# A change to a kernel

A Trainium2 kernel in raw Bass. Each change is traced through the code before it is run; then its result is given, and at the end why.

## The inputs

From the reference program:

~~~python
kernel_name = 'mk_seq_preln_d1_jaxref_r8_f87ca2'
~~~

The reference program's inputs, by name, type and shape:

~~~text
L0_attn_x: float32 [8, 256, 128]
L0_attn_W1q: float32 [128, 128]
L0_attn_b1q: float32 [128]
L0_attn_W2q: float32 [128, 128]
L0_attn_b2q: float32 [128]
L0_attn_W1k: float32 [128, 128]
L0_attn_b1k: float32 [128]
L0_attn_W2k: float32 [128, 128]
L0_attn_b2k: float32 [128]
L0_attn_W1v: float32 [128, 128]
L0_attn_b1v: float32 [128]
L0_attn_W2v: float32 [128, 128]
L0_attn_b2v: float32 [128]
L0_attn_ln_w: float32 [128]
L0_attn_ln_b: float32 [128]
L0_ffn_gamma_x: float32 [128]
L0_ffn_gamma_slot: float32 [128]
L0_ffn_slot_embeds: float32 [8, 64, 128]
L0_ffn_w1: float32 [128, 512]
L0_ffn_w2: float32 [512, 128]
~~~

## The kernel

This version passes the check below. Parts that the changes do not touch are left out, as marked.

~~~python
from contextlib import ExitStack
import concourse.bass as bass
from concourse import mybir
F32 = mybir.dt.float32
F32R = mybir.dt.float32r
ALU = mybir.AluOpType
ACT = mybir.ActivationFunctionType
AX = mybir.AxisListType
LN_EPS = 1e-5
RMS_EPS = 1e-12
HI, LO = 0, 1
ATTN, ROUTE, EXPERT = range(3)
def build(nc, x, W1q, b1q, W2q, b2q, W1k, b1k, W2k, b2k, W1v, b1v, W2v, b2v, ln_w, ln_b,
          gamma_x, gamma_slot, slot_embeds, w1, w2, out):
    B, T, C = x.shape
    P = 128
    NT = T // P
    E = slot_embeds.shape[0] * slot_embeds.shape[1]
    NE = E // P
    HID = w1.shape[1]
    NH = HID // P
    NG = 2
    GH = NH // NG
    assert C == P and NT == 2 and NE == 4 and NH == 4
    inv_scale = 1.0 / float((C * T) ** 0.5)
    SW = T + P
    X_GROUPS = [(0, 1), (1, 3), (3, 5), (5, B)]
# ... lines 28 to 30 left out
    with ctx:
        def sb(name, shape, dt=F32):
            return ctx.enter_context(nc.sbuf_tensor(name, [P] + list(shape), dt))
        def sem(name):
            return ctx.enter_context(nc.semaphore(name))
# ... lines 36 to 53 left out
        slotT_s = sb("slotT_s", [2, E], F32R)
        w1_raw = sb("w1_raw", [HID])
        w1_s = sb("w1_s", [2, HID], F32R)
        w2_raw = sb("w2_raw", [NH, C])
        w2_s = sb("w2_s", [2, NH, C], F32R)
        ident = sb("ident", [P])
        mask = sb("mask", [SW])
        minus_half = sb("minus_half", [B * NT])
        gelu_warm = sb("gelu_warm", [1])
        x_bst = sb("x_bst", [B, NT, 6])
        x_mv = sb("x_mv", [B, NT, 2])
        x_ve = sb("x_ve", [B * NT])
        x_rs = sb("x_rs", [B * NT])
# ... lines 67 to 86 left out
        z_cur = sb("z_cur", [NT, C])
        x1_all = sb("x1_all", [B, NT, C])
        z_all = sb("z_all", [B, NT, C])
        zT_all = sb("zT_all", [B, 2, T], F32R)
        slots_all = sb("slots_all", [B, 2, E], F32R)
        CT_all = sb("CT_all", [B, NE, T])
        ZC_all = sb("ZC_all", [B, NT])
        rZC_all = sb("rZC_all", [B, NT])
        z_st = sb("z_st", [NT, C])
        zT_st = sb("zT_st", [2, T], F32R)
        nmC = sb("nmC", [NT])
        nmD = sb("nmD", [NE])
        ZD = sb("ZD", [NE])
        rZD = sb("rZD", [NE])
        Cx = sb("Cx", [NT, E])
        Dx = sb("Dx", [NE, T])
        Dn = sb("Dn", [NE, T])
        D_sb = sb("D_sb", [NT, E])
        CT_st = sb("CT_st", [NE, T])
        h_f = sb("h_f", [NG, GH, E])
        h_hi = sb("h_hi", [NG, GH, E], F32R)
        h_lo = sb("h_lo", [NG, GH, E], F32R)
        PT_sb = sb("PT_sb", [E])
        P_sb = sb("P_sb", [NE, C])
        out_sb = sb("out_sb", [NT, C])
        ps = ctx.enter_context(nc.psum_tensor("ps", [P, 8, 512], F32))
        xT_ps = ps[:, 0, 0:T]
        hqk_ps = ps[:, 1, :].rearrange("p (m t) -> p m t", m=2)
        hv_ps = ps[:, 2, 0:T]
        qk_ps = ps[:, 3, :].rearrange("p (m t) -> p m t", m=2)
        v_ps = ps[:, 4, 0:NT * C].rearrange("p (t c) -> p t c", t=NT)
        s_ps = ps[:, 5, 0:SW]
        a_ps = ps[:, 6, 0:NT * C].rearrange("p (t c) -> p t c", t=NT)
        zT_ps = ps[:, 7, 0:T]
        slotT_ps = ps[:, 0, :]
        L_ps = ps[:, 1:3, :]
        LT_ps = ps[:, 3:5, :].rearrange("p k (e t) -> p (k e) t", e=2)
        D_ps = ps[:, 5:7, :]
        CT_ps = ps[:, 5:7, :].rearrange("p k (e t) -> p (k e) t", e=2)
        slots_ps = ps[:, 0, :]
        h_ps = [ps[:, 3:5, :], ps[:, 1:3, :]]
        PT_ps = ps[:, 7, :]
        P_ps = ps[:, 5, :].rearrange("p (e c) -> p e c", e=NE)
        out_ps = ps[:, 6, 0:NT * C].rearrange("p (t c) -> p t c", t=NT)
        ld_x = [sem(f"ld_x{g}") for g in range(len(X_GROUPS))]
        ld_W1, ld_W2, ld_b1, ld_b2, ld_rows, ld_slot, ld_w = (
            sem("ld_W1"), sem("ld_W2"), sem("ld_b1"), sem("ld_b2"), sem("ld_rows"), sem("ld_slot"),
            sem("ld_w"))
        ident_set, mask_set, half_set, gelu_warmed = (
            sem("ident_set"), sem("mask_set"), sem("half_set"), sem("gelu_warmed"))
# ... lines 137 to 148 left out
        xb_ready, x1_ready = sem("xb_ready"), sem("x1_ready")
        z_stats, z_moments, z_u_set, z_w_set, z_rstd, z_ready = (
            sem("z_stats"), sem("z_moments"), sem("z_u_set"), sem("z_w_set"), sem("z_rstd"), sem("z_ready"))
        x1_saved, z_saved = sem("x1_saved"), sem("z_saved")
        z_turned, zT_hi, zT_lo = sem("z_turned"), sem("zT_hi"), sem("zT_lo")
        z_staged, zT_staged = sem("z_staged"), sem("zT_staged")
        LT_mm, L_mm, D_max, C_max = sem("LT_mm"), sem("L_mm"), sem("D_max"), sem("C_max")
        D_exp, C_exp, ZD_inv, ZC_inv, Dn_ready = (
            sem("D_exp"), sem("C_exp"), sem("ZD_inv"), sem("ZC_inv"), sem("Dn_ready"))
        D_turned, D_ready, C_turned, CT_ready = sem("D_turned"), sem("D_ready"), sem("C_turned"), sem("CT_ready")
        slots_mm, slots_hi, slots_lo = sem("slots_mm"), sem("slots_hi"), sem("slots_lo")
        CT_staged = sem("CT_staged")
        h_mm, h_ready, h_hi_ready, h_lo_ready, PT_mm = (
            sem("h_mm"), sem("h_ready"), sem("h_hi_ready"), sem("h_lo_ready"), sem("PT_mm"))
        PT_ready, P_turned, P_ready, out_mm, out_ready = (
            sem("PT_ready"), sem("P_turned"), sem("P_ready"), sem("out_mm"), sem("out_ready"))
        out_stored = sem("out_stored")
        block = ctx.enter_context(nc.Block())
        SCHEDULE = [(ATTN, -1, 4), (ATTN, 4, B - 1), (ATTN, B - 1, B + 1), (ROUTE, -1, 0), (ATTN, B + 1, B + 2),
                    (ROUTE, 0, 1), (ATTN, B + 2, B + 3), (ROUTE, 1, 2), (ROUTE, 2, B - 2),
                    (ROUTE, B - 2, B - 1), (EXPERT, -1, 0), (ROUTE, B - 1, B), (EXPERT, 0, 2),
                    (EXPERT, 2, B - 1), (EXPERT, B - 1, B + 1)]
        LOOPS = [(ATTN, 4, B - 1), (ROUTE, 2, B - 2), (EXPERT, 2, B - 1)]
        def run(eng, phases, before):
            for part in SCHEDULE:
                phase, k0, k1 = part
                stages = phases[phase]
                if part in LOOPS:
                    before.get((phase, k0), lambda: None)()
                    if not stages:
                        continue
                    offsets = [o for o, _ in stages]
                    with eng.Fori(k0, k1) as k:
                        at = {o: in_register(eng, k + o, k0 + o, k1 - 1 + o) for o in range(min(offsets), max(offsets) + 2)}
                        for o, stage in stages:
                            stage(at[o], at[o + 1])
                else:
                    for k in range(k0, k1):
                        before.get((phase, k), lambda: None)()
                        for o, stage in stages:
                            if 0 <= k + o < B:
                                stage(k + o, k + o + 1)
        def in_register(eng, value, least, most):
            return eng.snap(eng.to_reg(value), min_val=least, max_val=most)
        def last_batch(b):
            return isinstance(b, int) and b == B - 1
        def freed(eng, semaphore, count):
            if not (isinstance(count, int) and count <= 0):
                eng.wait_ge(semaphore, count)
        def own_instruction(eng):
            eng.wait_ge(half_set, 1)
        @block.sync
        def _(sp):
# ... lines 202 to 215 left out
            def save_x1(b, n):
                own_instruction(sp)
                sp.wait_ge(x1_ready, n)
                sp.dma_start(x1_all[:, b], x1_cur[:, :, :]).then_inc(x1_saved, 16)
            def save_z(b, n):
                own_instruction(sp)
                sp.wait_ge(z_ready, n)
                sp.dma_start(z_all[:, b], z_cur[:, :, :]).then_inc(z_saved, 16)
            def stage_zT(b, n):
                own_instruction(sp)
                sp.wait_ge(zT_hi, n)
                sp.wait_ge(zT_lo, n)
                freed(sp, L_mm, b)
                sp.dma_start(zT_st[:, :, :].bitcast(F32), zT_all[:, b].bitcast(F32)).then_inc(zT_staged, 16)
            def stage_z(b, n):
                landed = 16 * n if isinstance(n, int) else in_register(sp, 16 * n, 16, 16 * B)
                own_instruction(sp)
                sp.wait_ge(z_saved, landed)
                freed(sp, slots_mm, b)
                sp.dma_start(z_st[:, :, :], z_all[:, b]).then_inc(z_staged, 16)
            def stage_CT(b, n):
                if last_batch(b):
                    return
                own_instruction(sp)
                sp.wait_ge(CT_ready, n)
                freed(sp, out_mm, b)
                sp.dma_start(CT_st[:, :, :], CT_all[:, b]).then_inc(CT_staged, 16)
            def store(b, n):
                own_instruction(sp)
                sp.wait_ge(out_ready, n)
                sp.dma_start(out_v[:, b], out_sb[:, :, :]).then_inc(out_stored, 16)
            run(sp, [[(-2, save_x1), (-2, save_z)], [(0, stage_z), (2, stage_zT)], [(0, stage_CT), (-1, store)]],
                {(ATTN, B - 1): lambda: stage_zT(0, 1)})
            sp.wait_ge(out_stored, 16 * B)
        @block.gpsimd
        def _(pool):
            nc.gpsimd.memset(minus_half[:, :], -0.5).then_inc(half_set, 1)
            nc.gpsimd.memset(ident[:, :], 0.0).then_inc(ident_set, 1)
            nc.gpsimd.memset(mask[:, :], inv_scale).then_inc(mask_set, 1)
            pool.wait_ge(ident_set, 1)
            nc.gpsimd.affine_select(out=ident[:, :], in_=ident[:, :], compare_op=ALU.not_equal, fill=1.0,
                                    base=0, pattern=[[-1, P]], channel_multiplier=1).then_inc(ident_set, 1)
            for row, b in ((b2v_row, b2v), (lnw_row, ln_w)):
                pool.dma_start(row[:, :], b.partition_broadcast(P)).then_inc(ld_rows, 16)
            def load_slots():
                pool.dma_start(slot_raw[:, :, :],
                               slot_embeds.rearrange("e t c -> (e t) c").rearrange("(k p) c -> p k c", p=P)
                               ).then_inc(ld_slot, 16)
                pool.dma_start(gx_col[:, :], gamma_x[:, None]).then_inc(ld_slot, 16)
                pool.dma_start(gs_col[:, :], gamma_slot[:, None]).then_inc(ld_slot, 16)
            def mask_triangles():
                pool.wait_ge(mask_set, 1)
                for c0 in (0, T):
                    tri = mask[:, c0:c0 + P]
                    nc.gpsimd.affine_select(out=tri, in_=tri, compare_op=ALU.is_ge, fill=0.0, base=0,
                                            pattern=[[1, P]], channel_multiplier=-1).then_inc(mask_set, 1)
            def x_rsqrt(g):
                b0, b1 = X_GROUPS[g]
                cols = slice(b0 * NT, b1 * NT)
                pool.wait_ge(half_set, 1)
                pool.wait_ge(x_moments, g + 1)
                nc.gpsimd.tensor_scalar(x_ve[:, cols], x_mv[:, b0:b1, :, 1].rearrange("p b t -> p (b t)"),
                                        LN_EPS, 1.0, ALU.add, ALU.mult).then_inc(x_eps, 1)
                pool.wait_ge(x_eps, g + 1)
                nc.gpsimd.tensor_tensor(x_rs[:, cols], x_ve[:, cols], minus_half[:, 0:(b1 - b0) * NT], ALU.pow
                                        ).then_inc(x_rstd, 1)
            def slot_rsqrt():
                pool.wait_ge(slot_ms_set, 1)
                nc.gpsimd.tensor_tensor(slot_r[:, :], slot_ms[:, :], minus_half[:, 0:NE], ALU.pow
                                        ).then_inc(slot_r_set, 1)
            def experts_rest(i, w_s, w_raw):
                pool.wait_ge(w_hi, i + 1)
                nc.gpsimd.tensor_tensor(w_s[:, LO], w_raw, w_s[:, HI].bitcast(F32), ALU.subtract).then_inc(w_lo, 1)
            def x_plus_bias(b, n):
                freed(pool, x1_ready, b)
                nc.gpsimd.tensor_tensor(xb[:, :, :], x_sb[:, b],
                                        lnb_row[:, :].unsqueeze(1).to_broadcast([P, NT, C]), ALU.add
                                        ).then_inc(xb_ready, 1)
            def a_rsqrt(b, n):
                own_instruction(pool)
                pool.wait_ge(a_moments, n)
                nc.gpsimd.tensor_scalar(a_ve[:, :], a_mv[:, :, 1], LN_EPS, 1.0, ALU.add, ALU.mult
                                        ).then_inc(a_eps, 1)
                pool.wait_ge(a_eps, n)
                freed(pool, x1_ready, b)
                nc.gpsimd.tensor_tensor(a_rs[:, :], a_ve[:, :], minus_half[:, 0:NT], ALU.pow).then_inc(a_rstd, 1)
            def z_rsqrt(b, n):
                pool.wait_ge(z_w_set, n)
                nc.gpsimd.tensor_tensor(z_rs[:, :], z_w[:, :], minus_half[:, 0:NT], ALU.pow).then_inc(z_rstd, 1)
            def z_normalise(b, n):
                landed = 16 * b if isinstance(b, int) else in_register(pool, 16 * b, 16, 16 * B)
                own_instruction(pool)
                pool.wait_ge(z_rstd, n)
                freed(pool, z_turned, b)
                freed(pool, z_saved, landed)
                for t in range(NT):
                    last = nc.gpsimd.tensor_scalar(z_cur[:, t], x1_cur[:, t], z_nm[:, t:t + 1], z_rs[:, t:t + 1],
                                                   ALU.add, ALU.mult)
                last.then_inc(z_ready, 1)
            def D_normalise(b, n):
                own_instruction(pool)
                pool.wait_ge(ZD_inv, n)
                freed(pool, D_turned, b)
                for e in range(NE):
                    last = nc.gpsimd.tensor_scalar(Dn[:, e], Dx[:, e], rZD[:, e:e + 1], 1.0, ALU.mult, ALU.mult)
                last.then_inc(Dn_ready, 1)
            def before_start():
                x_rsqrt(0)
                pool.dma_start(lnb_row[:, :], ln_b.partition_broadcast(P)).then_inc(ld_rows, 16)
            def before_0():
                x_rsqrt(1)
                mask_triangles()
            def before_1():
                pool.wait_ge(ld_rows, 48)
                load_slots()
                x_rsqrt(2)
            def before_2():
                experts_rest(0, w1_s, w1_raw[:, :])
            def before_3():
                x_rsqrt(3)
                slot_rsqrt()
            run(pool, [[(-1, x_plus_bias), (-2, z_rsqrt), (-2, z_normalise), (-1, a_rsqrt)],
                       [(1, D_normalise)], []],
                {(ATTN, -1): before_start, (ATTN, 0): before_0, (ATTN, 1): before_1, (ATTN, 2): before_2,
                 (ATTN, 3): before_3, (ATTN, B - 1): lambda: experts_rest(1, w2_s, w2_raw[:, :, :])})
        @block.scalar
        def _(act):
            act.wait_ge(half_set, 1)
            nc.scalar.activation(gelu_warm[:, :], minus_half[:, 0:1], ACT.Gelu).then_inc(gelu_warmed, 1)
            def x_group(g):
                act.wait_ge(ld_x[g], 16)
                act.wait_ge(x_rstd, g + 1)
                act.wait_ge(x_nb_set, g + 1)
            def x_normalise(b, n):
                freed(act, x_turned, b)
                for t in range(NT):
# ... lines 352 to 354 left out
                last.then_inc(xn_ready, 1)
            def hidden_qk(b, n):
                freed(act, v_mm, b)
                act.wait_ge(hid_mm, 2 * b + 1)
                for m in range(2):
                    nc.scalar.activation(hidT[:, m], hqk_ps[:, m], ACT.Gelu, bias=b1_col[:, m:m + 1]
                                         ).then_inc(hid_ready, 1)
            def hidden_v(b, n):
                act.wait_ge(hid_mm, 2 * b + 2)
                nc.scalar.activation(hidT[:, 2], hv_ps, ACT.Gelu, bias=b1_col[:, 2:3]).then_inc(hid_ready, 1)
            def xT_round(b, n):
                act.wait_ge(x_turned, n)
                freed(act, hid_mm, 2 * b)
                nc.scalar.copy(xT_s[:, HI], xT_ps).then_inc(xT_hi, 1)
            def qk(b, n):
                act.wait_ge(qk_mm, n)
                freed(act, s_mm, b)
                for m in range(2):
                    nc.scalar.activation(qkT[:, m], qk_ps[:, m], ACT.Identity, bias=b2_col[:, m:m + 1]
                                         ).then_inc(qk_ready, 1)
            def zT_round(b, n):
                act.wait_ge(z_turned, n)
                nc.scalar.copy(zT_all[:, b, HI], zT_ps).then_inc(zT_hi, 1)
            def round_experts():
                act.wait_ge(ld_w, 32)
                nc.scalar.copy(w1_s[:, HI], w1_raw[:, :]).then_inc(w_hi, 1)
                nc.scalar.copy(w2_s[:, HI], w2_raw[:, :, :]).then_inc(w_hi, 1)
            def slot_squares():
                act.wait_ge(ld_slot, 48)
                for e in range(NE):
                    nc.scalar.activation(slot_sq[:, e], slot_raw[:, e], ACT.Square,
                                         accum_out=slot_ss[:, e:e + 1]).then_inc(slot_sq_done, 1)
            def slot_round():
                act.wait_ge(slot_turned, 1)
                act.wait_ge(gg_set, 1)
                nc.scalar.activation(slotT_s[:, HI], slotT_ps, ACT.Identity, scale=gg_col[:, 0:1]
                                     ).then_inc(slotT_hi, 1)
            def D_back(b, n):
                act.wait_ge(D_turned, n)
                freed(act, slots_mm, b)
                nc.scalar.copy(D_sb[:, :, :], D_ps).then_inc(D_ready, 1)
            def exp_D(b, n):
                act.wait_ge(D_max, n)
                freed(act, Dn_ready, b)
                freed(act, ZD_inv, b)
                for e in range(NE):
                    last = nc.scalar.activation(Dx[:, e], LT_ps[:, e], ACT.Exp, bias=nmD[:, e:e + 1],
                                                accum_out=ZD[:, e:e + 1])
                last.then_inc(D_exp, 1)
            def slots_round(b, n):
                act.wait_ge(slots_mm, n)
                nc.scalar.activation(slots_all[:, b, HI], slots_ps, ACT.Identity, scale=gx_col[:, 0:1]
                                     ).then_inc(slots_hi, 1)
            def exp_C(b, n):
                act.wait_ge(C_max, n)
                freed(act, C_turned, b)
                for t in range(NT):
                    last = nc.scalar.activation(Cx[:, t], L_ps[:, t], ACT.Exp, bias=nmC[:, t:t + 1],
                                                accum_out=ZC_all[:, b, t:t + 1])
                last.then_inc(C_exp, 1)
            def gelu_group(g):
                def stage(b, n):
                    act.wait_ge(h_mm, NG * b + g + 1)
                    freed(act, h_lo_ready, NG * b + g - 1)
                    nc.scalar.activation(h_f[:, g], h_ps[g], ACT.Gelu).then_inc(h_ready, 1)
                    act.wait_ge(h_ready, NG * b + g + 1)
                    freed(act, PT_mm, NG * b + g - 1)
                    nc.scalar.copy(h_hi[:, g], h_f[:, g]).then_inc(h_hi_ready, 1)
                return stage
            def P_copy(b, n):
                act.wait_ge(P_turned, n)
                freed(act, out_mm, b)
                nc.scalar.copy(P_sb[:, :, :], P_ps).then_inc(P_ready, 1)
            def before_0():
                x_group(1)
                act.wait_ge(ld_b1, 48)
                act.wait_ge(ld_b2, 32)
            def before_2():
                slot_squares()
                x_group(2)
            run(act, [[(1, x_normalise), (-3, zT_round), (0, hidden_qk), (0, hidden_v), (1, xT_round), (0, qk)],
                      [(0, D_back), (1, exp_D), (0, slots_round), (1, exp_C)],
                      [(1, gelu_group(0)), (1, gelu_group(1)), (0, P_copy)]],
                {(ATTN, -1): lambda: x_group(0), (ATTN, 0): before_0, (ATTN, 1): round_experts, (ATTN, 2): before_2,
                 (ATTN, 4): lambda: x_group(3), (ATTN, B - 1): slot_round})
        @block.vector
        def _(dve):
            def x_moments_of(g):
                b0, b1 = X_GROUPS[g]
                dve.wait_ge(ld_x[g], 16)
                for b in range(b0, b1):
                    for t in range(NT):
                        last = nc.vector.bn_stats(x_bst[:, b, t], x_sb[:, b, t])
                last.then_inc(x_stats, 1)
                dve.wait_ge(x_stats, g + 1)
                for b in range(b0, b1):
                    for t in range(NT):
                        last = nc.vector.bn_aggr(x_mv[:, b, t], x_bst[:, b, t])
                last.then_inc(x_moments, 1)
            def x_bias(g):
                b0, b1 = X_GROUPS[g]
                cols = slice(b0 * NT, b1 * NT)
                dve.wait_ge(x_moments, g + 1)
                dve.wait_ge(x_rstd, g + 1)
                nc.vector.scalar_tensor_tensor(out=x_nb[:, cols],
                                               in0=x_mv[:, b0:b1, :, 0].rearrange("p b t -> p (b t)"), scalar=-1.0,
                                               in1=x_rs[:, cols], op0=ALU.mult, op1=ALU.mult).then_inc(x_nb_set, 1)
            def split_W1():
                dve.wait_ge(ld_W1, 48)
                nc.vector.tensor_copy(W1_s[:, :, HI], W1_raw[:, :, :]).then_inc(W1_split, 1)
                dve.wait_ge(W1_split, 1)
                nc.vector.tensor_tensor(W1_s[:, :, LO], W1_raw[:, :, :], W1_s[:, :, HI].bitcast(F32),
                                        ALU.subtract).then_inc(W1_split, 1)
            def slot_mean_square():
                dve.wait_ge(slot_sq_done, NE)
                nc.vector.tensor_scalar(slot_ms[:, :], slot_ss[:, :], 1.0 / C, RMS_EPS ** 2 / C,
                                        ALU.mult, ALU.max).then_inc(slot_ms_set, 1)
                dve.wait_ge(ld_slot, 48)
                nc.vector.tensor_tensor(gg_col[:, :], gx_col[:, :], gs_col[:, :], ALU.mult).then_inc(gg_set, 1)
            def slot_normalise():
                dve.wait_ge(slot_r_set, 1)
                for e in range(NE):
                    last = nc.vector.tensor_scalar(slot_n[:, e], slot_raw[:, e], slot_r[:, e:e + 1], None, ALU.mult)
                last.then_inc(slot_n_set, 1)
            def slot_rest():
                dve.wait_ge(slotT_hi, 1)
                nc.vector.scalar_tensor_tensor(out=slotT_s[:, LO], in0=slotT_ps, scalar=gg_col[:, 0:1],
                                               in1=slotT_s[:, HI].bitcast(F32), op0=ALU.mult, op1=ALU.subtract
                                               ).then_inc(slotT_lo, 1)
            def xT_rest(b, n):
                dve.wait_ge(xT_hi, n)
                freed(dve, hid_mm, 2 * b)
                nc.vector.tensor_tensor(xT_s[:, LO], xT_ps, xT_s[:, HI].bitcast(F32), ALU.subtract
                                        ).then_inc(xT_lo, 1)
# ... lines 489 to 494 left out
            def mask_scores(b, n):
                dve.wait_ge(s_mm, n)
                freed(dve, a_mm, b)
                nc.vector.tensor_tensor(sT[:, :], s_ps, mask[:, :], ALU.mult).then_inc(s_ready, 1)
            def a_sums(b, n):
                dve.wait_ge(a_mm, n)
                for t in range(NT):
                    last = nc.vector.bn_stats(a_bst[:, t], a_ps[:, t])
                last.then_inc(a_stats, 1)
# ... lines 504 to 526 left out
            def z_sums(b, n):
                dve.wait_ge(x1_ready, n)
                for t in range(NT):
                    last = nc.vector.bn_stats(z_bst[:, t], x1_cur[:, t])
                last.then_inc(z_stats, 1)
            def z_variance(b, n):
                own_instruction(dve)
                dve.wait_ge(z_stats, n)
# ... lines 535 to 543 left out
                nc.vector.tensor_tensor(z_w[:, :], z_mv[:, :, 1], z_u[:, :], ALU.max).then_inc(z_w_set, 1)
            def zT_rest(b, n):
                dve.wait_ge(zT_hi, n)
                nc.vector.tensor_tensor(zT_all[:, b, LO], zT_ps, zT_all[:, b, HI].bitcast(F32), ALU.subtract
                                        ).then_inc(zT_lo, 1)
            def max_D(b, n):
                dve.wait_ge(LT_mm, n)
                freed(dve, D_exp, b)
                nc.vector.tensor_reduce(nmD[:, :], LT_ps, AX.X, ALU.max, negate=True).then_inc(D_max, 1)
            def max_C(b, n):
                dve.wait_ge(L_mm, n)
                freed(dve, C_exp, b)
                nc.vector.tensor_reduce(nmC[:, :], L_ps, AX.X, ALU.max, negate=True).then_inc(C_max, 1)
            def invert_ZD(b, n):
                dve.wait_ge(D_exp, n)
                freed(dve, Dn_ready, b)
                nc.vector.reciprocal(rZD[:, :], ZD[:, :]).then_inc(ZD_inv, 1)
            def CT_copy(b, n):
                dve.wait_ge(C_turned, n)
                nc.vector.tensor_copy(CT_all[:, b], CT_ps).then_inc(CT_ready, 1)
                nc.vector.reciprocal(rZC_all[:, b], ZC_all[:, b]).then_inc(ZC_inv, 1)
            def slots_rest(b, n):
                dve.wait_ge(slots_hi, n)
                nc.vector.scalar_tensor_tensor(out=slots_all[:, b, LO], in0=slots_ps, scalar=gx_col[:, 0:1],
                                               in1=slots_all[:, b, HI].bitcast(F32), op0=ALU.mult,
                                               op1=ALU.subtract).then_inc(slots_lo, 1)
            def h_rest(g):
                def stage(b, n):
                    dve.wait_ge(h_hi_ready, NG * b + g + 1)
                    freed(dve, PT_mm, NG * b + g - 1)
                    nc.vector.tensor_tensor(h_lo[:, g], h_f[:, g], h_hi[:, g].bitcast(F32), ALU.subtract
                                            ).then_inc(h_lo_ready, 1)
                return stage
            def PT_copy(b, n):
                dve.wait_ge(PT_mm, NG * b + NG)
                freed(dve, P_turned, b)
                nc.vector.tensor_copy(PT_sb[:, :], PT_ps).then_inc(PT_ready, 1)
            def finish(b, n):
                dve.wait_ge(out_mm, n)
                dve.wait_ge(ZC_inv, n)
                dve.wait_ge(x1_saved, 16 * n)
                freed(dve, out_stored, 16 * b)
                for t in range(NT):
                    last = nc.vector.scalar_tensor_tensor(out=out_sb[:, t], in0=out_ps[:, t],
                                                          scalar=rZC_all[:, b, t:t + 1], in1=x1_all[:, b, t],
                                                          op0=ALU.mult, op1=ALU.add)
                last.then_inc(out_ready, 1)
            def before_start():
                x_moments_of(0)
                x_bias(0)
                x_moments_of(1)
                split_W1()
            def before_0():
                x_bias(1)
                x_moments_of(2)
                dve.wait_ge(ld_rows, 48)
            def before_2():
                x_bias(2)
                x_moments_of(3)
                slot_mean_square()
            run(dve, [[(-1, mask_scores), (-2, residual), (-3, zT_rest), (-2, z_sums), (-2, z_variance), (-1, a_sums),
                       (1, xT_rest), (-1, a_centre), (0, v_bias)],
                      [(1, max_D), (1, max_C), (1, invert_ZD), (0, CT_copy), (0, slots_rest)],
                      [(1, h_rest(0)), (0, PT_copy), (1, h_rest(1)), (-1, finish)]],
                {(ATTN, -1): before_start, (ATTN, 0): before_0,
                 (ATTN, 1): lambda: dve.wait_ge(mask_set, 3), (ATTN, 2): before_2,
                 (ATTN, 3): lambda: x_bias(3), (ATTN, 4): slot_normalise,
                 (ATTN, B - 1): slot_rest})
        @block.tensor
        def _(pe):
            def three_pass(dst, stationary, moving, start, stop):
                nc.tensor.matmul(dst, stationary(HI), moving(HI), start=start, stop=False)
                nc.tensor.matmul(dst, stationary(HI), moving(LO), start=False, stop=False)
                return nc.tensor.matmul(dst, stationary(LO), moving(HI), start=False, stop=stop)
            def turn_x(b, n):
                pe.wait_ge(xn_ready, n)
                freed(pe, xT_hi, b)
                freed(pe, xT_lo, b)
                for t in range(NT):
                    last = nc.tensor.transpose(xT_ps[:, t * P:(t + 1) * P], xn[:, t], ident[:, :])
                last.then_inc(x_turned, 1)
            def hidden(b, n):
                pe.wait_ge(xT_hi, n)
                pe.wait_ge(xT_lo, n)
# ... lines 628 to 653 left out
            def attend(b, n):
# ... lines 655 to 658 left out
                nc.tensor.matmul(a_ps[:, 1], sT[:, P:T], v_sb[:, 0], start=True, stop=False)
                nc.tensor.matmul(a_ps[:, 1], sT[:, T:SW], v_sb[:, 1], start=False, stop=True).then_inc(a_mm, 1)
            def turn_z(b, n):
                pe.wait_ge(z_ready, n)
                freed(pe, zT_hi, b)
# ... lines 664 to 671 left out
                for e in range(NE):
                    last = nc.tensor.transpose(slotT_ps[:, e * P:(e + 1) * P], slot_n[:, e], ident[:, :])
                last.then_inc(slot_turned, 1)
            def logits_T(b, n):
                pe.wait_ge(zT_hi, n)
                pe.wait_ge(zT_lo, n)
                freed(pe, D_exp, b)
                for e in range(NE):
                    last = three_pass(LT_ps[:, e], lambda s: slotT_s[:, s, e * P:(e + 1) * P],
                                      lambda s: zT_all[:, b, s], True, True)
                last.then_inc(LT_mm, 1)
            def logits(b, n):
                pe.wait_ge(zT_staged, 16 * n)
                freed(pe, C_exp, b)
                for t in range(NT):
                    last = three_pass(L_ps[:, t], lambda s: zT_st[:, s, t * P:(t + 1) * P],
                                      lambda s: slotT_s[:, s], True, True)
                last.then_inc(L_mm, 1)
            def turn_D(b, n):
                pe.wait_ge(Dn_ready, n)
                freed(pe, CT_ready, b)
                for t in range(NT):
                    for e in range(NE):
                        last = nc.tensor.transpose(D_ps[:, t, e * P:(e + 1) * P], Dn[:, e, t * P:(t + 1) * P],
                                                   ident[:, :])
                last.then_inc(D_turned, 1)
            def turn_C(b, n):
                pe.wait_ge(C_exp, n)
                pe.wait_ge(D_ready, n)
                for e in range(NE):
                    for t in range(NT):
                        last = nc.tensor.transpose(CT_ps[:, e, t * P:(t + 1) * P], Cx[:, t, e * P:(e + 1) * P],
                                                   ident[:, :])
                last.then_inc(C_turned, 1)
            def slots(b, n):
                pe.wait_ge(D_ready, n)
                pe.wait_ge(z_staged, 16 * n)
                freed(pe, slots_lo, b)
                for t in range(NT):
                    last = nc.tensor.matmul(slots_ps, z_st[:, t], D_sb[:, t], start=(t == 0), stop=(t == NT - 1))
                last.then_inc(slots_mm, 1)
            def expert_hidden(g):
                def stage(b, n):
                    pe.wait_ge(slots_hi, n)
                    pe.wait_ge(slots_lo, n)
                    freed(pe, h_ready, NG * b + g - 1)
                    for j in range(GH):
                        m = g * GH + j
                        last = three_pass(h_ps[g][:, j], lambda s: w1_s[:, s, m * P:(m + 1) * P],
                                          lambda s: slots_all[:, b, s], True, True)
                    last.then_inc(h_mm, 1)
                return stage
            def expert_out(g):
                def stage(b, n):
                    pe.wait_ge(h_hi_ready, NG * b + g + 1)
                    pe.wait_ge(h_lo_ready, NG * b + g + 1)
                    if g == 0:
                        freed(pe, PT_ready, b)
                    for j in range(GH):
                        m = g * GH + j
                        last = three_pass(PT_ps, lambda s: w2_s[:, s, m],
                                          lambda s: (h_hi, h_lo)[s][:, g, j], m == 0, m == NH - 1)
                    last.then_inc(PT_mm, 1)
                return stage
            def turn_P(b, n):
                pe.wait_ge(PT_ready, n)
                freed(pe, P_ready, b)
                for e in range(NE):
                    last = nc.tensor.transpose(P_ps[:, e], PT_sb[:, e * P:(e + 1) * P], ident[:, :])
                last.then_inc(P_turned, 1)
            def combine(b, n):
                pe.wait_ge(P_ready, n)
                CT = CT_st
                if last_batch(b):
                    CT = CT_all[:, b]
# ... lines 747 to 749 left out
                for t in range(NT):
                    for e in range(NE):
                        last = nc.tensor.matmul(out_ps[:, t], CT[:, e, t * P:(t + 1) * P], P_sb[:, e],
                                                start=(e == 0), stop=(e == NE - 1))
                last.then_inc(out_mm, 1)
            def weights_in():
                pe.wait_ge(W1_split, 2)
            def attention_left_1_to_4():
                pe.wait_ge(slotT_lo, 1)
                pe.wait_ge(hid_ready, 3 * B)
                pe.wait_ge(qk_ready, 2 * B)
                pe.wait_ge(v_ready, B)
            def attention_left_the_rest():
                pe.wait_ge(s_ready, B)
                pe.wait_ge(ac_ready, B)
            def routing_left_1_to_4():
                pe.wait_ge(C_exp, B)
                pe.wait_ge(D_exp, B)
                pe.wait_ge(w_lo, 2)
            def routing_left_the_rest():
                pe.wait_ge(CT_ready, B)
                pe.wait_ge(zT_lo, B)
            run(pe, [[(-1, scores), (-3, turn_z), (0, hidden), (-1, attend), (1, turn_x), (0, project)],
                     [(1, logits_T), (0, turn_D), (1, logits), (0, slots), (0, turn_C)],
                     [(1, expert_hidden(0)), (0, expert_out(0)), (1, expert_hidden(1)), (0, expert_out(1)),
                      (-1, combine), (0, turn_P)]],
                {(ATTN, -1): lambda: pe.wait_ge(ident_set, 2), (ATTN, 0): weights_in,
                 (ATTN, B - 1): turn_slots, (ROUTE, -1): attention_left_1_to_4,
                 (ROUTE, 0): attention_left_the_rest, (EXPERT, -1): routing_left_1_to_4,
                 (EXPERT, 0): routing_left_the_rest})
_INS = ['L0_attn_x', 'L0_attn_W1q', 'L0_attn_b1q', 'L0_attn_W2q', 'L0_attn_b2q', 'L0_attn_W1k', 'L0_attn_b1k',
        'L0_attn_W2k', 'L0_attn_b2k', 'L0_attn_W1v', 'L0_attn_b1v', 'L0_attn_W2v', 'L0_attn_b2v', 'L0_attn_ln_w',
        'L0_attn_ln_b', 'L0_ffn_gamma_x', 'L0_ffn_gamma_slot', 'L0_ffn_slot_embeds', 'L0_ffn_w1', 'L0_ffn_w2']
_OUTS = [((8, 256, 128), 'float32')]
def kernel(**inputs):
# ... lines 785 to 790 left out
    for name in _INS:
        a = _np.ascontiguousarray(inputs[name])
        arrays[f"in_{name}_dram"] = a
        args.append(nc.dram_tensor(f"in_{name}_dram", a.shape, _mybir.dt.from_np(a.dtype), kind="ExternalInput").ap())
    for i, (shape, dtype) in enumerate(_OUTS):
        dt = _mybir.dt.from_np(_np.dtype(dtype))
        args.append(nc.dram_tensor(f"out_{i}_dram", shape, dt, kind="ExternalOutput").ap())
# ... lines 798 to 802 left out
~~~

## The check

Each version is built for the chip and then run in the instruction-level simulator with its race detector on. The run must end, and the outputs must be finite and agree with the reference within bounds. A version can fail by a data race, a semaphore race, a deadlock, NaN or inf, wrong values, a read of memory that it has not written, or a refusal by the build. The simulator fills memory that was never written with NaN and refuses most reads of bytes that still belong to an earlier tile.

## Change 1, to the kernel above

~~~diff
--- before.py
+++ after.py
@@ -57,6 +57,7 @@
         w2_raw = sb("w2_raw", [NH, C])
         w2_s = sb("w2_s", [2, NH, C], F32R)
         ident = sb("ident", [P])
+        ones = sb("ones", [P], F32R)
         mask = sb("mask", [SW])
         minus_half = sb("minus_half", [B * NT])
         gelu_warm = sb("gelu_warm", [1])
@@ -90,15 +91,16 @@
         zT_all = sb("zT_all", [B, 2, T], F32R)
         slots_all = sb("slots_all", [B, 2, E], F32R)
         CT_all = sb("CT_all", [B, NE, T])
-        ZC_all = sb("ZC_all", [B, NT])
-        rZC_all = sb("rZC_all", [B, NT])
         z_st = sb("z_st", [NT, C])
         zT_st = sb("zT_st", [2, T], F32R)
         nmC = sb("nmC", [NT])
         nmD = sb("nmD", [NE])
         ZD = sb("ZD", [NE])
         rZD = sb("rZD", [NE])
-        Cx = sb("Cx", [NT, E])
+        nmC_s = sb("nmC_s", [2, NT], F32R)
+        C_diag = sb("C_diag", [2, NT, P], F32R)
+        nmC_cols = sb("nmC_cols", [T])
+        C_arg = sb("C_arg", [NE, T])
         Dx = sb("Dx", [NE, T])
         Dn = sb("Dn", [NE, T])
         D_sb = sb("D_sb", [NT, E])
@@ -107,7 +109,8 @@
         h_hi = sb("h_hi", [NG, GH, E], F32R)
         h_lo = sb("h_lo", [NG, GH, E], F32R)
         PT_sb = sb("PT_sb", [E])
-        P_sb = sb("P_sb", [NE, C])
+        P_sb = sb("P_sb", [NE, C + 1])
+        rZC = sb("rZC", [NT])
         out_sb = sb("out_sb", [NT, C])
         ps = ctx.enter_context(nc.psum_tensor("ps", [P, 8, 512], F32))
         xT_ps = ps[:, 0, 0:T]
@@ -122,12 +125,12 @@
         L_ps = ps[:, 1:3, :]
         LT_ps = ps[:, 3:5, :].rearrange("p k (e t) -> p (k e) t", e=2)
         D_ps = ps[:, 5:7, :]
-        CT_ps = ps[:, 5:7, :].rearrange("p k (e t) -> p (k e) t", e=2)
         slots_ps = ps[:, 0, :]
+        nmC_ps = ps[:, 5, 0:T]
         h_ps = [ps[:, 3:5, :], ps[:, 1:3, :]]
         PT_ps = ps[:, 7, :]
         P_ps = ps[:, 5, :].rearrange("p (e c) -> p e c", e=NE)
-        out_ps = ps[:, 6, 0:NT * C].rearrange("p (t c) -> p t c", t=NT)
+        out_ps = ps[:, 6, 0:NT * (C + 1)].rearrange("p (t c) -> p t c", t=NT)
         ld_x = [sem(f"ld_x{g}") for g in range(len(X_GROUPS))]
         ld_W1, ld_W2, ld_b1, ld_b2, ld_rows, ld_slot, ld_w = (
             sem("ld_W1"), sem("ld_W2"), sem("ld_b1"), sem("ld_b2"), sem("ld_rows"), sem("ld_slot"),
@@ -152,23 +155,25 @@
         x1_saved, z_saved = sem("x1_saved"), sem("z_saved")
         z_turned, zT_hi, zT_lo = sem("z_turned"), sem("zT_hi"), sem("zT_lo")
         z_staged, zT_staged = sem("z_staged"), sem("zT_staged")
-        LT_mm, L_mm, D_max, C_max = sem("LT_mm"), sem("L_mm"), sem("D_max"), sem("C_max")
-        D_exp, C_exp, ZD_inv, ZC_inv, Dn_ready = (
-            sem("D_exp"), sem("C_exp"), sem("ZD_inv"), sem("ZC_inv"), sem("Dn_ready"))
-        D_turned, D_ready, C_turned, CT_ready = sem("D_turned"), sem("D_ready"), sem("C_turned"), sem("CT_ready")
+        LT_mm, D_max, D_exp, L_mm, C_max = sem("LT_mm"), sem("D_max"), sem("D_exp"), sem("L_mm"), sem("C_max")
+        C_max_hi, C_max_lo, C_diag_set, C_spread, C_cols_set = (
+            sem("C_max_hi"), sem("C_max_lo"), sem("C_diag_set"), sem("C_spread"), sem("C_cols_set"))
+        C_arg_ready, CT_ready = sem("C_arg_ready"), sem("CT_ready")
+        ZD_inv, Dn_ready, D_turned, D_ready = sem("ZD_inv"), sem("Dn_ready"), sem("D_turned"), sem("D_ready")
         slots_mm, slots_hi, slots_lo = sem("slots_mm"), sem("slots_hi"), sem("slots_lo")
         CT_staged = sem("CT_staged")
         h_mm, h_ready, h_hi_ready, h_lo_ready, PT_mm = (
             sem("h_mm"), sem("h_ready"), sem("h_hi_ready"), sem("h_lo_ready"), sem("PT_mm"))
-        PT_ready, P_turned, P_ready, out_mm, out_ready = (
-            sem("PT_ready"), sem("P_turned"), sem("P_ready"), sem("out_mm"), sem("out_ready"))
+        ones_set, P_ones_set = sem("ones_set"), sem("P_ones_set")
+        PT_ready, P_turned, P_ready, out_mm, ZC_inv, out_ready = (
+            sem("PT_ready"), sem("P_turned"), sem("P_ready"), sem("out_mm"), sem("ZC_inv"), sem("out_ready"))
         out_stored = sem("out_stored")
         block = ctx.enter_context(nc.Block())
         SCHEDULE = [(ATTN, -1, 4), (ATTN, 4, B - 1), (ATTN, B - 1, B + 1), (ROUTE, -1, 0), (ATTN, B + 1, B + 2),
-                    (ROUTE, 0, 1), (ATTN, B + 2, B + 3), (ROUTE, 1, 2), (ROUTE, 2, B - 2),
-                    (ROUTE, B - 2, B - 1), (EXPERT, -1, 0), (ROUTE, B - 1, B), (EXPERT, 0, 2),
+                    (ROUTE, 0, 1), (ATTN, B + 2, B + 3), (ROUTE, 1, 3), (ROUTE, 3, B - 2), (ROUTE, B - 2, B),
+                    (EXPERT, -1, 0), (ROUTE, B, B + 1), (EXPERT, 0, 1), (ROUTE, B + 1, B + 2), (EXPERT, 1, 2),
                     (EXPERT, 2, B - 1), (EXPERT, B - 1, B + 1)]
-        LOOPS = [(ATTN, 4, B - 1), (ROUTE, 2, B - 2), (EXPERT, 2, B - 1)]
+        LOOPS = [(ATTN, 4, B - 1), (ROUTE, 3, B - 2), (EXPERT, 2, B - 1)]
         def run(eng, phases, before):
             for part in SCHEDULE:
                 phase, k0, k1 = part
@@ -244,7 +249,7 @@
                 own_instruction(sp)
                 sp.wait_ge(out_ready, n)
                 sp.dma_start(out_v[:, b], out_sb[:, :, :]).then_inc(out_stored, 16)
-            run(sp, [[(-2, save_x1), (-2, save_z)], [(0, stage_z), (2, stage_zT)], [(0, stage_CT), (-1, store)]],
+            run(sp, [[(-2, save_x1), (-2, save_z)], [(-1, stage_z), (2, stage_zT)], [(0, stage_CT), (-1, store)]],
                 {(ATTN, B - 1): lambda: stage_zT(0, 1)})
             sp.wait_ge(out_stored, 16 * B)
         @block.gpsimd
@@ -263,6 +268,9 @@
                                ).then_inc(ld_slot, 16)
                 pool.dma_start(gx_col[:, :], gamma_x[:, None]).then_inc(ld_slot, 16)
                 pool.dma_start(gs_col[:, :], gamma_slot[:, None]).then_inc(ld_slot, 16)
+            def set_ones():
+                nc.gpsimd.memset(ones[:, :].bitcast(F32), 1.0).then_inc(ones_set, 1)
+                nc.gpsimd.memset(P_sb[:, :, C:C + 1], 1.0).then_inc(P_ones_set, 1)
             def mask_triangles():
                 pool.wait_ge(mask_set, 1)
                 for c0 in (0, T):
@@ -312,6 +320,15 @@
                     last = nc.gpsimd.tensor_scalar(z_cur[:, t], x1_cur[:, t], z_nm[:, t:t + 1], z_rs[:, t:t + 1],
                                                    ALU.add, ALU.mult)
                 last.then_inc(z_ready, 1)
+            def C_diagonals(b, n):
+                own_instruction(pool)
+                pool.wait_ge(C_max_lo, n)
+                freed(pool, C_spread, b)
+                for s in (HI, LO):
+                    for t in range(NT):
+                        last = nc.gpsimd.tensor_scalar(C_diag[:, s, t], ident[:, :],
+                                                       nmC_s[:, s, t:t + 1].bitcast(F32), 1.0, ALU.mult, ALU.mult)
+                last.then_inc(C_diag_set, 1)
             def D_normalise(b, n):
                 own_instruction(pool)
                 pool.wait_ge(ZD_inv, n)
@@ -330,12 +347,13 @@
                 load_slots()
                 x_rsqrt(2)
             def before_2():
+                set_ones()
                 experts_rest(0, w1_s, w1_raw[:, :])
             def before_3():
                 x_rsqrt(3)
                 slot_rsqrt()
             run(pool, [[(-1, x_plus_bias), (-2, z_rsqrt), (-2, z_normalise), (-1, a_rsqrt)],
-                       [(1, D_normalise)], []],
+                       [(0, D_normalise), (1, C_diagonals)], []],
                 {(ATTN, -1): before_start, (ATTN, 0): before_0, (ATTN, 1): before_1, (ATTN, 2): before_2,
                  (ATTN, 3): before_3, (ATTN, B - 1): lambda: experts_rest(1, w2_s, w2_raw[:, :, :])})
         @block.scalar
@@ -406,12 +424,8 @@
                 nc.scalar.activation(slots_all[:, b, HI], slots_ps, ACT.Identity, scale=gx_col[:, 0:1]
                                      ).then_inc(slots_hi, 1)
             def exp_C(b, n):
-                act.wait_ge(C_max, n)
-                freed(act, C_turned, b)
-                for t in range(NT):
-                    last = nc.scalar.activation(Cx[:, t], L_ps[:, t], ACT.Exp, bias=nmC[:, t:t + 1],
-                                                accum_out=ZC_all[:, b, t:t + 1])
-                last.then_inc(C_exp, 1)
+                act.wait_ge(C_arg_ready, n)
+                nc.scalar.activation(CT_all[:, b], C_arg[:, :, :], ACT.Exp).then_inc(CT_ready, 1)
             def gelu_group(g):
                 def stage(b, n):
                     act.wait_ge(h_mm, NG * b + g + 1)
@@ -424,7 +438,7 @@
             def P_copy(b, n):
                 act.wait_ge(P_turned, n)
                 freed(act, out_mm, b)
-                nc.scalar.copy(P_sb[:, :, :], P_ps).then_inc(P_ready, 1)
+                nc.scalar.copy(P_sb[:, :, 0:C], P_ps).then_inc(P_ready, 1)
             def before_0():
                 x_group(1)
                 act.wait_ge(ld_b1, 48)
@@ -432,8 +446,8 @@
             def before_2():
                 slot_squares()
                 x_group(2)
-            run(act, [[(1, x_normalise), (-3, zT_round), (0, hidden_qk), (0, hidden_v), (1, xT_round), (0, qk)],
-                      [(0, D_back), (1, exp_D), (0, slots_round), (1, exp_C)],
+            run(act, [[(1, x_normalise), (0, hidden_qk), (0, hidden_v), (-3, zT_round), (1, xT_round), (0, qk)],
+                      [(0, exp_D), (-2, slots_round), (0, exp_C), (-1, D_back)],
                       [(1, gelu_group(0)), (1, gelu_group(1)), (0, P_copy)]],
                 {(ATTN, -1): lambda: x_group(0), (ATTN, 0): before_0, (ATTN, 1): round_experts, (ATTN, 2): before_2,
                  (ATTN, 4): lambda: x_group(3), (ATTN, B - 1): slot_round})
@@ -552,16 +566,25 @@
                 nc.vector.tensor_reduce(nmD[:, :], LT_ps, AX.X, ALU.max, negate=True).then_inc(D_max, 1)
             def max_C(b, n):
                 dve.wait_ge(L_mm, n)
-                freed(dve, C_exp, b)
                 nc.vector.tensor_reduce(nmC[:, :], L_ps, AX.X, ALU.max, negate=True).then_inc(C_max, 1)
+                dve.wait_ge(C_max, n)
+                freed(dve, C_diag_set, b)
+                nc.vector.tensor_copy(nmC_s[:, HI], nmC[:, :]).then_inc(C_max_hi, 1)
+                dve.wait_ge(C_max_hi, n)
+                nc.vector.tensor_tensor(nmC_s[:, LO], nmC[:, :], nmC_s[:, HI].bitcast(F32), ALU.subtract
+                                        ).then_inc(C_max_lo, 1)
+            def subtract_max_C(b, n):
+                dve.wait_ge(C_spread, n)
+                nc.vector.tensor_copy(nmC_cols[:, :], nmC_ps).then_inc(C_cols_set, 1)
+                dve.wait_ge(C_cols_set, n)
+                dve.wait_ge(D_exp, n)
+                freed(dve, CT_ready, b)
+                nc.vector.tensor_tensor(C_arg[:, :, :], LT_ps, nmC_cols[:, :].unsqueeze(1).to_broadcast([P, NE, T]), ALU.add
+                                        ).then_inc(C_arg_ready, 1)
             def invert_ZD(b, n):
                 dve.wait_ge(D_exp, n)
                 freed(dve, Dn_ready, b)
                 nc.vector.reciprocal(rZD[:, :], ZD[:, :]).then_inc(ZD_inv, 1)
-            def CT_copy(b, n):
-                dve.wait_ge(C_turned, n)
-                nc.vector.tensor_copy(CT_all[:, b], CT_ps).then_inc(CT_ready, 1)
-                nc.vector.reciprocal(rZC_all[:, b], ZC_all[:, b]).then_inc(ZC_inv, 1)
             def slots_rest(b, n):
                 dve.wait_ge(slots_hi, n)
                 nc.vector.scalar_tensor_tensor(out=slots_all[:, b, LO], in0=slots_ps, scalar=gx_col[:, 0:1],
@@ -580,12 +603,13 @@
                 nc.vector.tensor_copy(PT_sb[:, :], PT_ps).then_inc(PT_ready, 1)
             def finish(b, n):
                 dve.wait_ge(out_mm, n)
+                nc.vector.reciprocal(rZC[:, :], out_ps[:, :, C]).then_inc(ZC_inv, 1)
+                dve.wait_ge(x1_saved, 16 * n)
                 dve.wait_ge(ZC_inv, n)
-                dve.wait_ge(x1_saved, 16 * n)
                 freed(dve, out_stored, 16 * b)
                 for t in range(NT):
-                    last = nc.vector.scalar_tensor_tensor(out=out_sb[:, t], in0=out_ps[:, t],
-                                                          scalar=rZC_all[:, b, t:t + 1], in1=x1_all[:, b, t],
+                    last = nc.vector.scalar_tensor_tensor(out=out_sb[:, t], in0=out_ps[:, t, 0:C],
+                                                          scalar=rZC[:, t:t + 1], in1=x1_all[:, b, t],
                                                           op0=ALU.mult, op1=ALU.add)
                 last.then_inc(out_ready, 1)
             def before_start():
@@ -601,9 +625,9 @@
                 x_bias(2)
                 x_moments_of(3)
                 slot_mean_square()
-            run(dve, [[(-1, mask_scores), (-2, residual), (-3, zT_rest), (-2, z_sums), (-2, z_variance), (-1, a_sums),
+            run(dve, [[(-1, mask_scores), (-2, residual), (-2, z_sums), (-2, z_variance), (-1, a_sums), (-3, zT_rest),
                        (1, xT_rest), (-1, a_centre), (0, v_bias)],
-                      [(1, max_D), (1, max_C), (1, invert_ZD), (0, CT_copy), (0, slots_rest)],
+                      [(0, subtract_max_C), (0, invert_ZD), (1, max_C), (-2, slots_rest), (1, max_D)],
                       [(1, h_rest(0)), (0, PT_copy), (1, h_rest(1)), (-1, finish)]],
                 {(ATTN, -1): before_start, (ATTN, 0): before_0,
                  (ATTN, 1): lambda: dve.wait_ge(mask_set, 3), (ATTN, 2): before_2,
@@ -675,34 +699,34 @@
             def logits_T(b, n):
                 pe.wait_ge(zT_hi, n)
                 pe.wait_ge(zT_lo, n)
-                freed(pe, D_exp, b)
+                freed(pe, C_arg_ready, b)
                 for e in range(NE):
                     last = three_pass(LT_ps[:, e], lambda s: slotT_s[:, s, e * P:(e + 1) * P],
                                       lambda s: zT_all[:, b, s], True, True)
                 last.then_inc(LT_mm, 1)
             def logits(b, n):
                 pe.wait_ge(zT_staged, 16 * n)
-                freed(pe, C_exp, b)
+                freed(pe, C_max, b)
                 for t in range(NT):
                     last = three_pass(L_ps[:, t], lambda s: zT_st[:, s, t * P:(t + 1) * P],
                                       lambda s: slotT_s[:, s], True, True)
                 last.then_inc(L_mm, 1)
+            def spread_max_C(b, n):
+                pe.wait_ge(C_diag_set, n)
+                freed(pe, D_ready, b - 1)
+                for s in (HI, LO):
+                    last = nc.tensor.matmul(nmC_ps, ones[:, :], C_diag[:, s].rearrange("p t c -> p (t c)"),
+                                            start=(s == HI), stop=(s == LO))
+                last.then_inc(C_spread, 1)
             def turn_D(b, n):
                 pe.wait_ge(Dn_ready, n)
-                freed(pe, CT_ready, b)
+                freed(pe, D_ready, b)
+                pe.wait_ge(C_cols_set, min(n + 1, B) if isinstance(n, int) else n + 1)
                 for t in range(NT):
                     for e in range(NE):
                         last = nc.tensor.transpose(D_ps[:, t, e * P:(e + 1) * P], Dn[:, e, t * P:(t + 1) * P],
                                                    ident[:, :])
                 last.then_inc(D_turned, 1)
-            def turn_C(b, n):
-                pe.wait_ge(C_exp, n)
-                pe.wait_ge(D_ready, n)
-                for e in range(NE):
-                    for t in range(NT):
-                        last = nc.tensor.transpose(CT_ps[:, e, t * P:(t + 1) * P], Cx[:, t, e * P:(e + 1) * P],
-                                                   ident[:, :])
-                last.then_inc(C_turned, 1)
             def slots(b, n):
                 pe.wait_ge(D_ready, n)
                 pe.wait_ge(z_staged, 16 * n)
@@ -755,6 +779,7 @@
             def weights_in():
                 pe.wait_ge(W1_split, 2)
             def attention_left_1_to_4():
+                pe.wait_ge(ones_set, 1)
                 pe.wait_ge(slotT_lo, 1)
                 pe.wait_ge(hid_ready, 3 * B)
                 pe.wait_ge(qk_ready, 2 * B)
@@ -763,14 +788,15 @@
                 pe.wait_ge(s_ready, B)
                 pe.wait_ge(ac_ready, B)
             def routing_left_1_to_4():
-                pe.wait_ge(C_exp, B)
-                pe.wait_ge(D_exp, B)
+                pe.wait_ge(C_max, B)
+                pe.wait_ge(C_arg_ready, B)
                 pe.wait_ge(w_lo, 2)
             def routing_left_the_rest():
-                pe.wait_ge(CT_ready, B)
+                pe.wait_ge(D_ready, B)
+                pe.wait_ge(P_ones_set, 1)
                 pe.wait_ge(zT_lo, B)
-            run(pe, [[(-1, scores), (-3, turn_z), (0, hidden), (-1, attend), (1, turn_x), (0, project)],
-                     [(1, logits_T), (0, turn_D), (1, logits), (0, slots), (0, turn_C)],
+            run(pe, [[(-1, scores), (0, hidden), (-3, turn_z), (-1, attend), (1, turn_x), (0, project)],
+                     [(0, spread_max_C), (1, logits), (-1, turn_D), (1, logits_T), (-1, slots)],
                      [(1, expert_hidden(0)), (0, expert_out(0)), (1, expert_hidden(1)), (0, expert_out(1)),
                       (-1, combine), (0, turn_P)]],
                 {(ATTN, -1): lambda: pe.wait_ge(ident_set, 2), (ATTN, 0): weights_in,
~~~

### Trace

1. The hunks, in order (B=8, T=256, C=P=128, NT=2, NE=4, E=512).
- SBUF: `ones` [128] F32R is added. `ZC_all`, `rZC_all` and `Cx` go. `nmC_s`, `C_diag` (both F32R), `nmC_cols`, `C_arg` and `rZC` come. `P_sb` becomes [4,129].
- PSUM: `CT_ps` goes, `nmC_ps` is bank 5 columns 0:256, and `out_ps` is bank 6 columns 0:258.
- Semaphores: `C_exp` and `C_turned` go, and the C chain, `ones_set` and `P_ones_set` come.
- SCHEDULE: ROUTE runs k=-1..9 with loop 3..5, and ROUTE 8 and 9 interleave with EXPERT.
- SP: `stage_z` moves to offset -1.
- Pool: `set_ones` and `C_diagonals` are new, and `D_normalise` moves to offset 0.
- ACT: `exp_C` and `P_copy` are rewritten, and the stages are reordered.
- DVE: `max_C` is extended, `subtract_max_C` is new, `CT_copy` goes, `finish` is rewritten, and the stages are reordered.
- PE: the waits of `logits_T`, `logits` and `turn_D` change, `spread_max_C` is new, `turn_C` goes, and the phase waits and stage order change.

2. Operand legality.
- `ones` is declared F32R, written by `memset(ones[:, :].bitcast(F32), 1.0)`, and read as a float32r stationary operand. Every other F32R matmul operand printed is written through its F32R view or by DMA. Does the build accept an F32-view memset as producer? The Trainium skill does not say, so this stays open as a build risk.
- `C_diag` is written by Pool under its F32R name, from SBUF only. `ident` and the scalar are SBUF too, so no Pool operand touches PSUM.
- `subtract_max_C` takes one PSUM input (`LT_ps`) and one SBUF input.
- The `nmC_ps` output is 256 fp32 and the `out_ps[:, t]` output is 129 fp32 at element offsets 0 and 129, inside one bank.
- SBUF growth is about 4 KiB per partition net; the total cannot be formed.

3. Arithmetic. ones.T @ diag(nmC) places -max of token t in column t on all partitions. `C_arg` is then LT minus that max, and `CT_all` is its exponent. Column 128 of `P_sb` is 1.0, so `combine` yields the normaliser in `out_ps[:, :, C]`. `P_copy` writes only 0:128 and leaves the ones intact. PE waits `ones_set` at ROUTE -1 and `P_ones_set` at EXPERT 0, before the first readers.

4. Deadlock in ROUTE? The orders per trip k are:
- PE: spread(k), logits(k+1), turn_D(k-1), logits_T(k+1), slots(k-1).
- DVE: subtract(k), invert(k), max_C(k+1), slots_rest(k-2), max_D(k+1).
- ACT: exp_D(k), slots_round(k-2), exp_C(k), D_back(k-1).
- Pool: D_normalise(k), C_diagonals(k+1).

k=-1: logits(0), logits_T(0), max_C(0), max_D(0) and C_diagonals(0) depend only on attention results.
k=0: spread(0), exp_D(0), subtract(0) and invert(0) run. logits_T(1) needs `C_arg_ready`≥1, which subtract(0) gives.
k=4: turn_D(3) needs `Dn_ready`≥4 (trip 3), `D_ready`≥3 (trip 3) and `C_cols_set`≥5 (subtract(4), after spread(4), which is earlier on PE). D_normalise(4) needs `D_turned`≥4 from turn_D(3), which needs nothing from Pool trip 4. slots(3) needs `slots_lo`≥3 from slots_rest(2), which follows max_C(5) and slots_round(2). D_back(3) needs `slots_mm`≥3 from trip 3. All of these are reachable.
k=8: turn_D(7) waits `C_cols_set`≥min(9,8)=8, which is met. In the loop n+1 is at most 6. No cycle appears.

5. Bank 5 is shared by `nmC_ps` and `D_ps`.
- spread(4) waits `D_ready`≥3, so D_back(2) has read the bank.
- turn_D(3) waits `C_cols_set`≥5, so the copy of `nmC_ps` is complete.
- spread(5) waits `D_ready`≥4, which covers D_back(3).
- spread(0) follows `attention_left_the_rest` (`s_ready`≥8), which frees `s_ps`.
- Did spread(b+1) need `C_cols_set`≥b+1? For b≥1, turn_D(b-1) waited for it. For spread(1), logits_T(1) waited `C_arg_ready`≥1, which DVE raises after waiting `C_cols_set`≥1.

Each overwrite has its wait.

6. `LT_ps`, banks 3-4. The readers are max_D, exp_D and subtract. exp_D(b) waits `D_max`, subtract(b) waits `D_exp`≥n, and logits_T(b+1) waits `C_arg_ready`≥b+1. The three readers are serialised and the chain frees the banks. In `L_ps` only max_C reads, and `freed(pe, C_max, b)` covers it.

7. Same-engine reuse on DVE.
- `nmC`: reduce(b+1) overwrites what the `C_max_lo` instruction of b read. Between them subtract(b) waits `C_spread`≥b+1. That comes from spread(b), after `C_diag_set`, after Pool's wait on `C_max_lo`≥b+1, so it is ordered.
- `nmC_cols`: copy(b+1) comes after max_D(b+1), which waited `LT_mm`≥b+2. PE raised that after `C_arg_ready`≥b+1.
- `nmC_s`: guarded by `freed(dve, C_diag_set, b)`.
- `C_diag`: guarded by `freed(pool, C_spread, b)`.
- `C_arg`: guarded by `freed(dve, CT_ready, b)`.
- `rZC`: reciprocal(b+1) waits `out_mm`≥b+2. Ordering after finish(b) needs an `out_ready` wait in `combine`, whose lines 747-749 are left out.

8. Waits lost with `turn_C` and `CT_copy`.
- `combine(7)` reads `CT_all[:, 7]` directly, and `CT_ready`≥8 was dropped from `routing_left_the_rest`. Its replacement is `D_ready`≥8. D_back(7) at ACT k=8 follows exp_C(7) at k=7, but ACT waits on no `CT_ready`. The PSUM page of the Trainium skill calls the ScalarE queue strict FIFO, which fixes start order. The left-out lines of `combine` decide whether an explicit wait exists, so this stays unsettled.
- `ZC_inv` is now both raised and waited inside `finish`.

9. The interleaved tail.
- EXPERT -1: expert_hidden(0) writes banks 3-4 and 1-2 after `C_arg_ready`≥8 and `C_max`≥8.
- ROUTE 8 uses banks 5-6 and 0. slots(7) needs `slots_lo`≥7 from DVE k=8, after h_rest(0), whose producers are earlier.
- EXPERT 0: turn_P(0) writes bank 5 after `D_ready`≥8.
- EXPERT 1: combine(0) writes bank 6.
- ROUTE 9: slots_round(7) and slots_rest(7) read bank 0. expert_hidden(7) waits `slots_lo`≥8 much later.
- Bank 7: `zT_lo`≥8 is waited before expert_out.

The tail is ordered throughout.

10. SP. stage_z(b) waits `slots_mm`≥b, one trip back. stage_zT(k+2) waits `L_mm`≥k+2 from logits(k+1) on PE trip k. Can `zT_staged`≥16n be met early? The next DMA is issued only after `L_mm` rises, so one DMA is in flight at a time. stage_zT(1) at ROUTE -1 waits `zT_hi`≥2, long since met. stage_zT(7) needs zT(7) from ATTN k=10, which needs nothing behind SP's later stages.

11. ATTN reorder. `turn_z` now follows `hidden`, and `zT_round` follows `hidden_v`. `zT_rest` comes later on DVE, after a_sums(k-1). attend(k-1) follows turn_z on PE and does not wait on `zT_lo` in the printed lines. The order across engines is consistent.

12. Weighing. No printed line gives a race, a cycle or a wrong value that is certain. Besides the `rZC` item of step 7, two points stay open. The first is met at build: the F32-view memset into `ones` feeding a float32r matmul. The second is the `CT_all[:, 7]` read in `combine`. Neither is shown to fail by the printed lines. The riskiest new access is turn_D overwriting bank 5 while `nmC_ps` is copied, and `pe.wait_ge(C_cols_set, min(n + 1, B) ...)` closes it. The forecast is a pass, with a build refusal as the likeliest alternative.

Verdict before the run: it passes the check (chance of passing: 57 in 100).

### Result

The version passed the check.

## Why change 1 passed

A near version failed with a data race:

~~~text
PsumBankConflict: PSUM bank conflict (core 0): DVE READ(ps) and the earlier Activation READ(ps) both use PSUM bank 3, partitions 0-31, and nothing orders them: the earlier instruction is Activation instruction #81 and engine DVE is only synchronized with Activation instructions through #79.
Prior Instruction I-739 : ACT Activation out=[dt.float32@Dx_set+256:[[1024, 128], [1, 256]], dt.float32@ZD_set+1:[[4, 128], [1, 1]]] in=[dt.float32@ps_set+1792:[[4096, 128], [1, 256]], dt.float32@nmD_set+1:[[4, 128], [1, 1]], 1, 0] func=ActivationFunctionType.Exp 
[cut]
~~~

From that version to this one:

~~~diff
--- before.py
+++ after.py
@@ -578,5 +578,5 @@
                 nc.vector.tensor_copy(nmC_cols[:, :], nmC_ps).then_inc(C_cols_set, 1)
                 dve.wait_ge(C_cols_set, n)
-                dve.wait_ge(LT_mm, n)
+                dve.wait_ge(D_exp, n)
                 freed(dve, CT_ready, b)
                 nc.vector.tensor_tensor(C_arg[:, :, :], LT_ps, nmC_cols[:, :].unsqueeze(1).to_broadcast([P, NE, T]), ALU.add
@@ -700,5 +700,4 @@
                 pe.wait_ge(zT_hi, n)
                 pe.wait_ge(zT_lo, n)
-                freed(pe, D_exp, b)
                 freed(pe, C_arg_ready, b)
                 for e in range(NE):
@@ -791,5 +790,4 @@
             def routing_left_1_to_4():
                 pe.wait_ge(C_max, B)
-                pe.wait_ge(D_exp, B)
                 pe.wait_ge(C_arg_ready, B)
                 pe.wait_ge(w_lo, 2)
~~~

The change gave `LT_ps` (PSUM banks 3-4) a new reader, the DVE add in `subtract_max_C`, beside the ScalarE `exp_D`. Both only read, but the Trainium skill, "PSUM — Partial Sum Buffer", states that two engines on one bank and quadrant at once collide, reads against reads included, and that colliding readers mostly get wrong data. The message applies the same rule.

The near version had `dve.wait_ge(LT_mm, n)` before that add. That wait orders the add after the PE writes only. The message names a DVE read and an earlier ACT Exp, `I-739`, writing `Dx` and `ZD` from bank 3: that is `exp_D`. Its input offset 1792 = 3×512+256 is `LT_ps[:, 1]`. The DVE instruction is not printed; it is likely the add, since `max_D` is ordered by `act.wait_ge(D_max, n)` for the same batch.

This version has `dve.wait_ge(D_exp, n)`. `D_exp` rises on the last Exp of the batch, so the readers run as `max_D`, `exp_D`, add. The `LT_mm` order survives through `D_max`. `C_arg_ready` now implies `D_exp`, so the two PE waits on `D_exp` could go.

The earlier kernel needed no such wait: its only DVE reader of `LT_ps` was `max_D`, held by `D_max` and `freed(dve, D_exp, b)`. Behaviour on a chip is not run.

The trace in hindsight. Step 6 decided it: the chain `D_max`, `D_exp`, `C_arg_ready` serialises the three readers of banks 3-4. Step 12 named the bank 5 overwrite as the riskiest access; the near version broke at bank 3 instead.

Step 2 is false in "about 4 KiB per partition net". Added: 512+16+2048+1024+4096+16+8 = 7720 bytes. Removed: 64+64+4096 = 4224. The net growth is 3496 bytes, about 3.4 KiB.

The pass settles two doubts for the checker: the build accepts the F32-view memset into `ones`, and the `CT_all[:, 7]` read in `combine` raised no race. The `rZC` item of step 7 rested on left-out lines of `combine`; step 11 rested on those of `attend`.

To carry over. When a change adds a reader of a PSUM bank that another engine already reads, check that a wait, direct or through a chain of waits, orders the two reads, and not only each of them after the matmul that filled the bank. Two engines reading one bank and quadrant at once also collide.
